# A change to a kernel

A Trainium2 kernel in raw Bass. Each change is traced through the code before it is run; then its result is given, and at the end why.

## The inputs

From the reference program:

~~~python
kernel_name = 'mk_sandwich_d1_jaxref_r4_61a4e9'
~~~

The reference program's inputs, by name, type and shape:

~~~text
L0_attn_x: float32 [8, 512, 256]
L0_attn_W_in: float32 [256, 1024]
L0_attn_b_in: float32 [1024]
L0_attn_conv_w: float32 [512, 1, 4]
L0_attn_conv_b: float32 [512]
L0_attn_W_bc: float32 [512, 1024]
L0_attn_b_bc: float32 [1024]
L0_attn_log_decay: float32 [512]
L0_attn_W_out: float32 [512, 256]
L0_attn_b_out: float32 [256]
L0_ffn_attention_mask: float32 [4, 1, 1024, 1024]
L0_ffn_position_ids: int32 [4, 1024]
L0_ffn_router_w: float32 [256, 1]
L0_ffn_router_b: float32 [1]
L0_ffn_wq: float32 [256, 256]
L0_ffn_wk: float32 [256, 256]
L0_ffn_wv: float32 [256, 256]
L0_ffn_wo: float32 [256, 256]
L0_ffn_w1: float32 [256, 1024]
L0_ffn_w2: float32 [1024, 256]
L0_ffn_ln1: float32 [256]
L0_ffn_ln2: float32 [256]
~~~

## The kernel

This version passes the check below. Parts that the changes do not touch are left out, as marked.

~~~python
from contextlib import ExitStack
import numpy as np
import concourse.bass as bass
from concourse import mybir
P = 128
NB, NT, D = 8, 512, 256
DI, TAPS = 512, 4
H, HD, F = 16, 16, 1024
NP_ROWS, S_TAB = 4, 1024
SLOTS = int(0.125 * NT)
KC = SLOTS - 1
TT = NT // P
KD, KI, KF = D // P, DI // P, F // P
PAIRS = NB // 2
# ... lines 15 to 20 left out
U32 = mybir.dt.uint32
# ... lines 22 to 24 left out
C_W, C_UNSEL, C_COS, C_SIN, C_MROW, C_OROW = D, D + 1, D + 2, D + 10, D + 18, D + 19
PAY = D + 20
# ... lines 27 to 37 left out
def shape_constants():
# ... lines 39 to 43 left out
    for b in range(NB):
# ... lines 45 to 51 left out
class Signal:
    def __init__(self, sem, events):
        self.sem, self.n, self.index = sem, len(events), {e: k + 1 for k, e in enumerate(events)}
    def at(self, rep, event=None):
        return rep * self.n + (self.index[event] if event is not None else self.n)
def began(rep):
    return not isinstance(rep, int) or rep >= 0
def build(nc, x, W_in, b_in, conv_w, conv_b, W_bc, b_bc, log_decay, W_out, b_out, mask, pos, router_w,
          router_b, wq, wk, wv, wo, w1, w2, ln1, ln2, consts, out):
    ctx = ExitStack()
    with ctx:
        def sb(name, shape, dt=F32):
            return ctx.enter_context(nc.sbuf_tensor(name, [P] + list(shape), dt))
        def semaphore(name):
            return ctx.enter_context(nc.semaphore(name))
        def signal(name, events):
            return Signal(semaphore(name), events)
        WinH, WinL = sb("WinH", [KD, 2 * DI], F32R), sb("WinL", [KD, 2 * DI], F32R)
        WbcH, WbcL = sb("WbcH", [KI, 2 * DI], F32R), sb("WbcL", [KI, 2 * DI], F32R)
        WoutH, WoutL = sb("WoutH", [KI, D], F32R), sb("WoutL", [KI, D], F32R)
        Wqkv, Wo = sb("Wqkv", [KD, 3 * D]), sb("Wo", [KD, D])
        W1, W2 = sb("W1", [KD, F]), sb("W2", [KF, D])
        K = sb("K", [K_ALL])
        ident = K[:, K_ID:K_ID + P]
        cols = sb("cols", [R_ALL])
        convw = sb("convw", [KI, TAPS])
        rw, bout, rb = sb("rw", [D]), sb("bout", [D]), sb("rb", [1])
        decay, hbin, vbias = sb("decay", [KI]), sb("hbin", [KI]), sb("vbias", [KI])
        tokc = sb("tokc", [NB, TT, TCW])
        X = sb("X", [2, TT, D])
        LNH, LNL = sb("LNH", [KD, NT], F32R), sb("LNL", [KD, NT], F32R)
        U = sb("U", [2, TAPS - 1 + NT])
        V = sb("V", [2, NT])
        S = sb("S", [2, NT])
        SH, SL = sb("SH", [KI, NT], F32R), sb("SL", [KI, NT], F32R)
        G = sb("G", [KI, NT])
        Y = sb("Y", [2, NT])
# ... lines 89 to 91 left out
        YH, YL = sb("YH", [KI, NT], F32R), sb("YL", [KI, NT], F32R)
        A = sb("A", [TT, D])
        HB = sb("HB", [TT, D])
        XR, junk = HB, HB[:, 0:2, :].rearrange("p i d -> p (i d)")
        pay = sb("pay", [2, TT, PAY])
        onehot = sb("onehot", [2, TT, SLOTS])
        tpos = sb("tpos", [NB * TT])
        stats, mv, ve, rs = sb("stats", [3, TT, 6]), sb("mv", [3, TT, 2]), sb("ve", [4, TT]), sb("rs", [4, TT])
        neg, negr = sb("neg", [3, TT]), sb("negr", [3, TT])
        half = sb("half", [TT])
        nge, tie, rank = sb("nge", [TT]), sb("tie", [TT]), sb("rank", [TT])
        big = sb("big", [7168])
# ... lines 104 to 108 left out
        GS, MR, HS, HN = carve(PAY), carve(NT), carve(D), carve(D)
# ... lines 110 to 116 left out
        KB = [KB0, AT_]
        AT = AT_.rearrange("p (h n) -> p h n", h=HP)
        HTT = AT_[:, 0:2 * D].rearrange("p (k q n) -> p k q n", k=KD, q=2)
        GE = KB0.rearrange("p (k n) -> p k n", k=KF)
        X1S, FS, OS = QK[:, 0:D], QK[:, D:2 * D], RT[:, 0:D]
# ... lines 122 to 128 stand in the diff
        mx, rden = sb("mx", [H]), sb("rden", [H])
        bhalf = half[:, 0:1]
        ang = A[:, 0, :].rearrange("p (r f) -> p r f", f=HALF)
        trn = A[:, 1, :].rearrange("p (r f) -> p r f", f=HALF)
        red = A[:, 2, :].rearrange("p (r f) -> p r f", f=HALF)
        bank = [ctx.enter_context(nc.psum_tensor(f"bank{i}", [P, 512], F32)) for i in range(8)]
        TURN, B5, B6, B7 = bank[4], bank[5], bank[6], bank[7]
        s_k, s_vec, s_win, s_wbc, s_wout, s_wb = (semaphore(n) for n in (
            "consts_in", "vectors_in", "win_in", "wbc_in", "wout_in", "wb_in"))
        x_in, xr_in, out_stored, mask_in, scattered = (semaphore(n) for n in (
            "x_in", "xr_in", "out_stored", "mask_in", "scattered"))
        set_pe = signal("set_pe", ["vectors", "positions"])
        set_act = signal("set_act", ["win", "edecay", "hbin", "wbc", "wout", "sin", "cos"])
        set_pool = signal("set_pool", ["wbc"])
        set_dve = signal("set_dve", ["half", "pos", "cols", "tokpos", "win", "pad", "vb1", "vbias", "ed1", "decay",
                                     "wout", "rows"] + [f"ang{i}" for i in range(17)]
                         + ["ln1a", "ln1b", "ln2a", "ln2b", "zero", "one0", "one1", "sczero"])
        T4, C4 = range(TT), range(KI)
        pre = signal("norm_x", [f"{k}{i}" for k in ("st", "ag") for i in T4] + ["ve", "neg"])
        roots = signal("roots", ["x", "mx"])
        x_norm = signal("x_norm", [f"{i}" for i in T4])
# ... lines 150 to 156 stand in the diff
        s_hi, s_lo = signal("s_hi", [f"{k}{c}" for c in C4 for k in ("", "r")]), signal("s_lo", [f"{c}" for c in C4])
        wbc = signal("wbc", [f"{k}{c}" for c in C4 for k in "bc"])
        b_out_ = signal("b_out", [f"{c}" for c in C4])
        ssm = signal("ssm", [f"{k}{c}" for c in C4 for k in ("scan", "c", "y")])
        y_hi, y_lo = signal("y_hi", [f"{c}" for c in C4]), signal("y_lo", [f"{c}" for c in C4])
        wout = signal("wout", [f"{i}" for i in T4])
        post = signal("post", [f"a{i}" for i in T4] + [f"{k}{i}" for k in ("as", "aa") for i in T4] + ["ave", "aneg"]
                      + [f"{k}{i}" for k in ("xs", "xg") for i in T4] + ["xve", "xneg"] + ["v1", "v2", "hve"]
                      + [f"w{i}" for i in T4] + ["wb"])
        scaled = signal("scaled", [f"{k}{i}" for k in "nhz" for i in T4])
        x1_out = signal("x1_out", ["tokc"] + [f"{k}{i}" for k in ("x1", "out") for i in T4])
        wrow = signal("wrow", [f"{i}" for i in T4])
        ranked = signal("ranked", [f"{k}{i}" for i in T4 for k in ("nge", "tie")] + ["rank", "unsel"]
                        + [f"hot{i}" for i in T4])
        bpe = signal("slots_pe", ["gather", "hnT", "maskT", "qk", "v", "mask", "qkT", "s0", "s1", "at0", "at1", "pv",
                                  "oT", "wo", "hn2T", "w1a", "w1b", "w2"])
        bact = signal("slots_act", ["gs", "hnT", "hnTT0", "hnTT1", "v00", "v01", "v10", "v11", "ms", "qT", "exp", "at0", "oT", "hn2T",
                                    "ge0", "ge1"])
        bdve = signal("slots_dve", ["idx", "st", "ag", "ve", "hs", "ss", "ssve", "hn", "mt", "r1", "r2", "r3", "q1",
                                    "q2", "kb0", "kb1", "sc0", "sc1", "max", "sub", "at1", "rden", "on", "x1s",
                                    "ss2", "ss2ve", "hn2", "x2", "ws", "ho", "f", "fst", "fag", "fve", "fn", "os"])
        bpool = signal("slots_roots", ["h", "hn", "hn2", "f"])
        x_rows = x.rearrange("b (i p) d -> b p i d", p=P)
        out_rows = out.rearrange("b (i p) d -> b p i d", p=P)
# ... lines 181 to 200 stand in the diff
            for step in ROW:
                name, k = step
                if name in BEFORE:
                    if not first:
                        do(name, t - 1, 1 - q, k)
                elif name in NEXT:
                    if not last:
                        do(name, t + 1, 1 - q, k)
                else:
                    do(name, t, q, k)
                if r is not None:
                    for n in SLOT_STEPS[q].get(step, ()):
                        do("slots", r, 0, n)
        def run_all(eng, do):
            do("pre_s", 0, 0, 0)
            do("pre_n", 0, 0, 0)
            do("turn", 0, 0, 0)
            do("turn", 0, 0, 1)
            run_row(do, 0, 0, first=True)
            run_row(do, 1, 1)
            run_row(do, 2, 0)
            with eng.Fori(1, PAIRS - 1) as p:
# ... lines 223 to 237 stand in the diff
        def _(sp):
            sp.dma_start(K[:, :], consts).then_inc(s_k, 16)
            sp.dma_start(X[:, 0], x_rows[0]).then_inc(x_in, 16)
            sp.dma_start(rawin, W_in.rearrange("(k p) n -> p k n", p=P)).then_inc(s_win, 16)
            for v, r, n in ((b_in, R_BIN, 8), (b_bc, R_BBC, 8), (conv_b, R_CB, 4), (log_decay, R_LD, 4),
# ... lines 243 to 257 left out
            def residual(t):
                if began(t - 1):
                    sp.wait_ge(ranked.sem, ranked.at(t - 1))
                sp.dma_start(XR[:, :, :], x_rows[t]).then_inc(xr_in, 16)
            def next_x(t, q):
                if began(t - 2):
# ... lines 264 to 266 left out
            def store(t):
                sp.wait_ge(x1_out.sem, x1_out.at(t))
# ... lines 269 to 273 left out
            with sp.Fori(1, PAIRS - 1) as p:
# ... lines 275 to 280 left out
            next_x(NB - 1, 1)
            store(NB - 3)
            residual(NB - 2)
            store(NB - 2)
            residual(NB - 1)
            store(NB - 1)
            sp.wait_ge(out_stored, 16 * NB)
            sp.wait_ge(scattered, 16 * PAIRS)
        @block.tensor
        def _(pe):
# ... lines 291 to 304 left out
            def turn(t, q, k):
                if k == 0:
# ... lines 307 to 309 left out
                    if not is_row(t, 1):
                        if began(t - 3):
                            pe.wait_ge(ranked.sem, ranked.at(t - 3, "tie3"))
                    if began(t - 1):
# ... lines 314 to 318 left out
                    mm = pe.transpose(TURN[:, i * P:(i + 1) * P], X[:, q, i, k * P:(k + 1) * P], ident)
                mm.then_inc(turned.sem, 1)
            def into(t, q, c, j):
                if c == 0 and j == 0:
                    pe.wait_ge(ln_hi.sem, ln_hi.at(t))
# ... lines 324 to 339 stand in the diff
            def out_of(t, q):
                pe.wait_ge(y_lo.sem, y_lo.at(t))
                b = 2 * out_pair(q)
                for i in T4:
                    if i % 2 == 0:
# ... lines 345 to 353 stand in the diff
                if c == 0 and j == 0:
                    pe.wait_ge(s_hi.sem, s_hi.at(t))
# ... lines 356 to 365 stand in the diff
                elif j == 0:
                    pe.wait_ge(b_out_.sem, b_out_.at(t, f"{c - 2}"))
                else:
                    pe.wait_ge(ssm.sem, ssm.at(t, f"c{c - 2}"))
                m = 4 * j + c
                split_product(bank[2 * b_pair(c, q) + j][:, :], WbcH, WbcL, SH, SL, KI, slice(m * P, (m + 1) * P),
                              slice(0, NT), wbc.sem, False)
            def spread(t, q):
                pe.wait_ge(post.sem, post.at(t, "wb"))
                if is_row(t, NB - 1) or is_row(t, NB - 2):
                    if began(t - 1):
                        pe.wait_ge(ranked.sem, ranked.at(t - 1))
                else:
                    pe.wait_ge(ln_lo.sem, ln_lo.at(t + 2))
                for i in T4:
                    pe.transpose(TURN[:, i * P:(i + 1) * P],
# ... lines 382 to 390 stand in the diff
                mm.then_inc(bpe.sem, 1)
            def b2(r):
                pe.wait_ge(bdve.sem, bdve.at(r, "hn"))
                for k in range(KD):
                    mm = pe.transpose(B6[:, k * P:(k + 1) * P], HN[:, k * P:(k + 1) * P], ident)
                mm.then_inc(bpe.sem, 1)
                pe.wait_ge(mask_in, r * 16 + 16)
# ... lines 398 to 400 left out
            def b3(r):
# ... lines 402 to 410 left out
                pe.wait_ge(bdve.sem, bdve.at(r, "mt"))
# ... lines 412 to 416 left out
            def b4(r):
                pe.wait_ge(bdve.sem, bdve.at(r, "q2"))
# ... lines 419 to 421 left out
            def b5(r):
                pe.wait_ge(bact.sem, bact.at(r, "qT"))
                for g in range(2):
                    pe.wait_ge(bdve.sem, bdve.at(r, f"kb{g}"))
# ... lines 426 to 429 left out
                    for q in range(2):
                        kb = KB[g].rearrange("p (q n) -> p q n", q=2)
                        mm = pe.matmul(bank[6 + g][half_rows[q], :], QT[:, g, half_rows[q]], kb[:, q, :],
                                       start=True, stop=True)
                    mm.then_inc(bpe.sem, 1)
            def b6(r):
                pe.wait_ge(bact.sem, bact.at(r, "exp"))
                for g in range(2):
                    for k in range(4):
                        hp = 4 * g + k
                        mm = pe.transpose(bank[6 + g][:, k * P:(k + 1) * P], SC[:, hp * P:(hp + 1) * P], ident)
                    mm.then_inc(bpe.sem, 1)
            def b7(r):
                pe.wait_ge(bact.sem, bact.at(r, "at0"))
                pe.wait_ge(bdve.sem, bdve.at(r, "at1"))
# ... lines 445 to 449 left out
            def b8(r):
                pe.wait_ge(bdve.sem, bdve.at(r, "on"))
# ... lines 452 to 454 left out
            def b9(r):
# ... lines 456 to 459 left out
            def b10(r):
                pe.wait_ge(bdve.sem, bdve.at(r, "hn2"))
# ... lines 462 to 464 left out
            def b11(r):
                pe.wait_ge(bact.sem, bact.at(r, "hn2T"))
                for m in range(KF):
                    for k in range(KD):
                        mm = pe.matmul(bank[6 + m // 4][:, (m % 4) * P:(m % 4 + 1) * P], W1[:, k, m * P:(m + 1) * P],
                                       HT[:, k, :], start=(k == 0), stop=(k == KD - 1))
                    if m % 4 == 3:
                        mm.then_inc(bpe.sem, 1)
            def b12(r):
                pe.wait_ge(bact.sem, bact.at(r, "ge1"))
# ... lines 475 to 481 stand in the diff
                elif name in "ug":
                    into(t, q, k, "ug".index(name))
                elif name == "out_of":
                    out_of(t, q)
                elif name in "bc":
                    bc(t, q, k, "bc".index(name))
                elif name == "spread":
                    spread(t, q)
                elif name == "slots" and k <= len(B):
                    B[k - 1](t)
            run_all(pe, do)
        @block.scalar
        def _(act):
# ... lines 495 to 497 left out
            def setup_more():
                act.wait_ge(set_dve.sem, set_dve.at(0, "cols"))
                act.activation(decay[:, :], cols[:, R_LD:R_LD + KI], ACT.Exp).then_inc(set_act.sem, 1)
                act.mul(hbin[:, :], cols[:, R_BIN + KI:R_BIN + 2 * KI], 0.5).then_inc(set_act.sem, 1)
# ... lines 502 to 509 left out
            def scale_tiles(which, dst, src, done):
                for i in T4:
                    act.activation(dst(i), src(i), ACT.Identity, bias=negr[:, which, i:i + 1],
                                   scale=rs[:, which, i:i + 1]).then_inc(done.sem, 1)
            def pre_n(t, q):
                act.wait_ge(roots.sem, roots.at(t))
                scale_tiles(0, lambda i: X[:, q, i, :], lambda i: X[:, q, i, :], x_norm)
            def post_n(t):
                act.wait_ge(roots_post.sem, roots_post.at(t, "ma"))
                scale_tiles(1, lambda i: A[:, i, :], lambda i: A[:, i, :], scaled)
            def post_h(t, q):
                act.wait_ge(roots_post.sem, roots_post.at(t, "mx1"))
                scale_tiles(2, lambda i: HB[:, i, :], lambda i: pay[:, q, i, 0:D], scaled)
            def post_z(t):
# ... lines 524 to 528 left out
            def turn(t, k):
                act.wait_ge(turned.sem, turned.at(t, f"t{k}"))
                if began(t - 1):
                    act.wait_ge(win.sem, win.at(t - 1))
                act.copy(LNH[:, k, :], TURN[:, :]).then_inc(ln_hi.sem, 1)
            def u(t, q, c):
                act.wait_ge(win.sem, win.at(t, f"u{c}"))
                if c < 2:
                    if began(t - 1):
                        act.wait_ge(s_hi.sem, s_hi.at(t - 1, f"r{c + 2}"))
                else:
# ... lines 540 to 548 stand in the diff
                if c >= 2:
                    act.wait_ge(s_lo.sem, s_lo.at(t, f"{c - 2}"))
                elif began(t - 1):
                    act.wait_ge(s_lo.sem, s_lo.at(t - 1, f"{c + 2}"))
                act.activation(S[:, c % 2, :], V[:, c % 2, :], ACT.Silu).then_inc(s_hi.sem, 1)
                if began(t - 1):
                    act.wait_ge(wbc.sem, wbc.at(t - 1))
                act.activation(SH[:, c, :], V[:, c % 2, :], ACT.Silu).then_inc(s_hi.sem, 1)
            def gate(t, q, c):
                act.wait_ge(win.sem, win.at(t, f"g{c}"))
                if is_row(t, 0) and c == 0:
# ... lines 560 to 566 stand in the diff
                if c >= 2:
                    act.wait_ge(y_lo.sem, y_lo.at(t, f"{c - 2}"))
                else:
                    if began(t - 1):
                        act.wait_ge(y_lo.sem, y_lo.at(t - 1, f"{c + 2}"))
                act.activation(Y[:, c % 2, :], bank[2 * b_pair(c, q)][:, :], ACT.Identity,
                               bias=cols[:, R_BBC + c:R_BBC + c + 1]).then_inc(b_out_.sem, 1)
            def yhi(t, c):
                act.wait_ge(ssm.sem, ssm.at(t, f"y{c}"))
                if began(t - 1):
                    act.wait_ge(wout.sem, wout.at(t - 1))
                act.copy(YH[:, c, :], Y[:, c % 2, :]).then_inc(y_hi.sem, 1)
            def b1(r):
                act.wait_ge(bpe.sem, bpe.at(r, "gather"))
                act.copy(GS, B5[:, 0:PAY]).then_inc(bact.sem, 1)
            def b2(r):
# ... lines 583 to 588 left out
            def b3(r):
# ... lines 590 to 596 left out
            def b4(r):
                act.wait_ge(bpe.sem, bpe.at(r, "qkT"))
                act.copy(QT, B5[:, 0:D].rearrange("p (k n) -> p k n", k=KD)).then_inc(bact.sem, 1)
            def b5(r):
                act.wait_ge(bdve.sem, bdve.at(r, "sub"))
                sc = SC.rearrange("p (h k) -> p h k", h=H)[:, :, 0:KC]
                act.activation(sc, sc, ACT.Exp).then_inc(bact.sem, 1)
            def b6(r):
                act.wait_ge(bpe.sem, bpe.at(r, "at0"))
                act.copy(AT[:, 0:4, :], B6[:, :].rearrange("p (h n) -> p h n", h=4)).then_inc(bact.sem, 1)
            def b7(r):
                act.wait_ge(bpe.sem, bpe.at(r, "oT"))
                act.copy(HT, B6[:, 0:D].rearrange("p (k n) -> p k n", k=KD)).then_inc(bact.sem, 1)
            def b8(r):
                act.wait_ge(bpe.sem, bpe.at(r, "hn2T"))
                act.copy(HT, B6[:, 0:D].rearrange("p (k n) -> p k n", k=KD)).then_inc(bact.sem, 1)
            def b9(r):
                for g in range(2):
# ... lines 615 to 621 stand in the diff
                    if is_row(t, 0) and k == 1:
                        setup_more()
                elif name == "u":
                    u(t, q, k)
                elif name == "g":
                    gate(t, q, k)
                elif name == "silu":
                    silu(t, k)
                elif name == "pre_n":
                    pre_n(t, q)
                elif name == "post_n":
                    post_n(t)
                elif name == "post_h":
                    post_h(t, q)
                elif name == "post_z":
                    post_z(t)
                elif name == "b":
                    bout_(t, q, k)
                elif name == "yhi":
                    yhi(t, k)
                    if is_row(t, 0) and k == 3:
                        trig()
                elif name == "slots" and k in AT_STEP:
                    AT_STEP[k](t)
            run_all(act, do)
        @block.gpsimd
        def _(pool):
            def root(which, sig, rep, event, done, root_event, mean=True):
                pool.wait_ge(sig.sem, sig.at(rep, event))
                pool.tensor_tensor(rs[:, which, :], ve[:, which, :], half[:, :], ALU.pow).then_inc(done.sem, 1)
                if mean:
                    pool.wait_ge(done.sem, done.at(rep, root_event))
                    pool.tensor_tensor(negr[:, which, :], neg[:, which, :], rs[:, which, :], ALU.mult).then_inc(done.sem, 1)
# ... lines 655 to 663 left out
            def post_a(t, q):
                if q == 0 and not is_row(t, 0):
                    if began((t // 2 if isinstance(t, int) else pair[0]) - 1):
                        pool.wait_ge(bpe.sem, bpe.at((t // 2 if isinstance(t, int) else pair[0]) - 1, "gather"))
# ... lines 668 to 670 left out
                pool.tensor_copy(pay[:, q, :, C_COS:PAY], tokc[:, t, :, :]).then_inc(x1_out.sem, 1)
                root(1, post, t, "aneg", roots_post, "a")
            def post_n(t, q):
                pool.wait_ge(xr_in, t * 16 + 16)
                for i in T4:
                    pool.wait_ge(scaled.sem, scaled.at(t, f"n{i}"))
                    pool.tensor_tensor(pay[:, q, i, 0:D], A[:, i, :], XR[:, i, :], ALU.add).then_inc(x1_out.sem, 1)
            def post_z(t, q):
                for i in T4:
                    pool.wait_ge(scaled.sem, scaled.at(t, f"z{i}"))
                    pool.tensor_tensor(A[:, i, :], A[:, i, :], pay[:, q, i, 0:D], ALU.add).then_inc(x1_out.sem, 1)
            pair = [None]
            def broot(r, event):
                pool.wait_ge(bdve.sem, bdve.at(r, event))
                pool.tensor_tensor(brs[:, :], bve[:, :], bhalf, ALU.pow).then_inc(bpool.sem, 1)
# ... lines 686 to 699 stand in the diff
                    root(0, pre, t, "neg", roots, "x")
                elif name == "turn" and k == 1 and is_row(t, 0):
                    setup_pool()
                elif name == "silu":
                    slo(t, k)
                elif name == "yhi":
                    ylo(t, k)
                elif name == "post_a":
                    post_a(t, q)
                elif name == "post_n":
                    post_n(t, q)
                elif name == "post_x":
                    root(2, post, t, "xneg", roots_post, "x1")
                    root(3, post, t, "hve", roots_post, "h", mean=False)
                elif name == "post_z":
                    post_z(t, q)
                elif name == "slots":
                    if k == 1:
                        pair[0] = t + 1
                        b1(t)
                    elif k == 9:
                        broot(t, "ss2ve")
                    elif k == 13:
                        b13(t)
            pool.wait_ge(set_dve.sem, set_dve.at(0, "half"))
            run_all(pool, do)
        @block.vector
        def _(dve):
# ... lines 728 to 735 left out
            def setup_first():
# ... lines 737 to 739 left out
                dve.wait_ge(set_act.sem, set_act.at(0, "win"))
                setup(dve.tensor_tensor(WinL[:, :, :], rawin, WinH[:, :, :].bitcast(F32), ALU.subtract))
                setup(dve.memset(U[:, :, 0:TAPS - 1], 0.0))
                setup(dve.tensor_tensor(vbias[:, :], cols[:, R_BIN:R_BIN + KI], convw[:, :, TAPS - 1], ALU.mult))
                setup(dve.tensor_tensor(vbias[:, :], vbias[:, :], cols[:, R_CB:R_CB + KI], ALU.add))
# ... lines 745 to 753 left out
            def setup_tokens():
                last_row = tpos[:, (NP_ROWS - 1) * TT:NP_ROWS * TT].unsqueeze(1)
                rest = tpos[:, NP_ROWS * TT:].rearrange("p (b i) -> p b i", i=TT)
                setup(dve.tensor_copy(rest, last_row.to_broadcast([P, NB - NP_ROWS, TT])))
                pb = tpos[:, :].unsqueeze(2).to_broadcast([P, NB * TT, HALF])
                fb = K[:, K_INV:K_INV + HALF].unsqueeze(1).to_broadcast([P, NB * TT, HALF])
# ... lines 760 to 769 left out
                setup(dve.tensor_copy(tokc[:, :, :, C_MROW - C_COS],
                                      K[:, K_MROW:K_MROW + NB * TT].rearrange("p (b i) -> p b i", i=TT)))
                setup(dve.tensor_copy(tokc[:, :, :, C_OROW - C_COS],
                                      K[:, K_OROW:K_OROW + NB * TT].rearrange("p (b i) -> p b i", i=TT)))
# ... lines 774 to 786 left out
            def statistics(which, sig, t, tag, src, eps, name, x1=False):
                for i in T4:
                    if x1:
                        dve.wait_ge(x1_out.sem, x1_out.at(t, f"x1{i}"))
                    dve.bn_stats(stats[:, which, i, :], src(i)).then_inc(sig.sem, 1)
                dve.wait_ge(sig.sem, sig.at(t, f"{tag[0]}3"))
                carry()
                for i in T4:
                    dve.bn_aggr(mv[:, which, i, :], stats[:, which, i, :]).then_inc(sig.sem, 1)
                dve.wait_ge(sig.sem, sig.at(t, f"{tag[1]}3"))
                dve.tensor_scalar(ve[:, which, :], mv[:, which, :, 1], eps, None, ALU.add).then_inc(sig.sem, 1)
                dve.tensor_scalar(neg[:, which, :], mv[:, which, :, 0], -1.0, None, ALU.mult).then_inc(sig.sem, 1)
            def pre_s(t, q):
                dve.wait_ge(x_in, t * 16 + 16)
                statistics(0, pre, t, ("st", "ag"), lambda i: X[:, q, i, :], 1e-5, "ve")
            def turn(t, k):
                dve.wait_ge(ln_hi.sem, ln_hi.at(t, f"k{k}"))
                dve.tensor_tensor(LNL[:, k, :], TURN[:, :], LNH[:, k, :].bitcast(F32), ALU.subtract).then_inc(ln_lo.sem, 1)
            def convolve(t, c):
                for j in range(TAPS - 1):
                    if j == 0:
                        dve.wait_ge(u_out.sem, u_out.at(t, f"v{c}"))
                    else:
                        dve.wait_ge(conv.sem, conv.at(t, f"{c}{j - 1}"))
                    dve.scalar_tensor_tensor(V[:, c % 2, :], U[:, c % 2, j:j + NT], convw[:, c, j:j + 1],
                                             V[:, c % 2, :], ALU.mult, ALU.add).then_inc(conv.sem, 1)
            def scan(t, c):
                dve.wait_ge(b_out_.sem, b_out_.at(t, f"{c}"))
                dve.tensor_tensor_scan(Y[:, c % 2, :], decay[:, c:c + 1].to_broadcast([P, NT]), Y[:, c % 2, :], 0.0,
                                       ALU.mult, ALU.add).then_inc(ssm.sem, 1)
            def c_and_gate(t, q, c):
                dve.wait_ge(wbc.sem, wbc.at(t, f"c{c}"))
                dve.wait_ge(ssm.sem, ssm.at(t, f"scan{c}"))
                dve.scalar_tensor_tensor(Y[:, c % 2, :], bank[2 * b_pair(c, q) + 1][:, :],
                                         cols[:, R_BBC + KI + c:R_BBC + KI + c + 1], Y[:, c % 2, :],
                                         ALU.add, ALU.mult).then_inc(ssm.sem, 1)
                dve.wait_ge(g_out.sem, g_out.at(t, f"g{c}"))
                dve.wait_ge(ssm.sem, ssm.at(t, f"c{c}"))
                dve.scalar_tensor_tensor(Y[:, c % 2, :], G[:, c, :], 1.0, Y[:, c % 2, :],
                                         ALU.add, ALU.mult).then_inc(ssm.sem, 1)
            def post_a(t, q):
                if is_row(t, 0):
                    dve.wait_ge(set_act.sem, set_act.at(0, "cos"))
                if began(t - 1):
                    dve.wait_ge(out_stored, (t - 1) * 16 + 16)
                for i in T4:
                    if i % 2 == 0:
                        dve.wait_ge(wout.sem, wout.at(t, f"{i + 1}"))
                    dve.tensor_tensor(A[:, i, :], bank[2 * out_pair(q) + i // 2][:, (i % 2) * D:(i % 2 + 1) * D], bout[:, :],
# ... lines 836 to 838 left out
            def post_x(t, q):
# ... lines 840 to 844 left out
                dve.wait_ge(post.sem, post.at(t, "v2"))
                dve.tensor_scalar(ve[:, 3, :], ve[:, 3, :], 1e-5, None, ALU.add).then_inc(post.sem, 1)
            def post_h(t, q):
                for i in T4:
                    dve.wait_ge(scaled.sem, scaled.at(t, f"h{i}"))
                    dve.tensor_tensor_reduce(out=A[:, i, :], in0=HB[:, i, :], in1=rw[:, :], scale=1.0, scalar=0.0,
                                             op0=ALU.mult, op1=ALU.add, accum_out=rank[:, i:i + 1]).then_inc(post.sem, 1)
                dve.wait_ge(post.sem, post.at(t, "w3"))
                dve.tensor_scalar(pay[:, q, :, C_W], rank[:, :], rb[:, 0:1], None, ALU.add).then_inc(post.sem, 1)
            def rank_(t, q, half_):
# ... lines 855 to 858 left out
                for i in (2 * half_, 2 * half_ + 1):
                    if i:
                        dve.wait_ge(ranked.sem, ranked.at(t, f"tie{i - 1}"))
                    dve.tensor_scalar(junk[:, :], TURN[:, :], w(i), None, ALU.is_ge, ALU.add,
                                      accum_out=nge[:, i:i + 1]).then_inc(ranked.sem, 1)
                    dve.wait_ge(ranked.sem, ranked.at(t, f"nge{i}"))
                    n = NT - P * i
                    dve.scalar_tensor_tensor(junk[:, 0:n], TURN[:, P * i:NT], w(i), K[:, K_TRI:K_TRI + n],
                                             ALU.is_equal, ALU.mult, accum_out=tie[:, i:i + 1]).then_inc(ranked.sem, 1)
                if half_ == 1:
                    dve.wait_ge(ranked.sem, ranked.at(t, "tie3"))
                    dve.tensor_tensor(rank[:, :], nge[:, :], tie[:, :], ALU.subtract).then_inc(ranked.sem, 1)
                    dve.tensor_scalar(pay[:, q, :, C_UNSEL], nge[:, :], float(KC), None, ALU.is_gt).then_inc(ranked.sem, 1)
                    dve.wait_ge(ranked.sem, ranked.at(t, "rank"))
                    for i in T4:
                        dve.tensor_scalar(onehot[:, q, i, :], K[:, K_IOTA:K_IOTA + SLOTS], rank[:, i:i + 1], None,
                                          ALU.is_equal).then_inc(ranked.sem, 1)
            def link(ins, r, event):
                ins.then_inc(bdve.sem, 1)
# ... lines 878 to 884 stand in the diff
                link(dve.bn_aggr(bmv[:, :], bst[:, :]), r, "ag")
                link(dve.tensor_scalar(bve[:, :], bmv[:, 1:2], 1e-5, None, ALU.add), r, "ve")
                dve.wait_ge(bpool.sem, bpool.at(r, "h"))
                link(dve.tensor_scalar(HS, GS[:, 0:D], bmv[:, 0:1], brs[:, 0:1], ALU.subtract, ALU.mult), r, "hs")
                link(dve.tensor_scalar(bss[:, :], bmv[:, 1:2], brs[:, 0:1], brs[:, 0:1], ALU.mult, ALU.mult), r, "ss")
                link(dve.tensor_scalar(bve[:, :], bss[:, :], 1e-6, None, ALU.add), r, "ssve")
                dve.wait_ge(bpool.sem, bpool.at(r, "hn"))
                link(dve.tensor_scalar(HN, HS, brs[:, 0:1], None, ALU.mult), r, "hn")
            def rms(r, src, ss, hn):
                link(dve.tensor_tensor_reduce(out=HN, in0=src, in1=src, scale=1.0, scalar=0.0, op0=ALU.mult,
                                              op1=ALU.add, accum_out=bss[:, :]), r, ss)
                link(dve.tensor_scalar(bve[:, :], bss[:, :], 1.0 / D, 1e-6, ALU.mult, ALU.add), r, ss + "ve")
                dve.wait_ge(bpool.sem, bpool.at(r, hn))
                link(dve.tensor_scalar(HN, src, brs[:, 0:1], None, ALU.mult), r, hn)
            def b2(r):
                dve.wait_ge(bpe.sem, bpe.at(r, "maskT"))
                link(dve.tensor_copy(MT, B7[:, :].rearrange("p (k n) -> p k n", k=TT)), r, "mt")
            def b3(r):
# ... lines 903 to 906 left out
                cos = GS[:, C_COS:C_COS + HALF]
                sin = GS[:, C_SIN:C_SIN + HALF].unsqueeze(1).to_broadcast([P, 2 * H, HALF])
                cos4 = cos.unsqueeze(1).unsqueeze(1).to_broadcast([P, 2 * H, 2, HALF])
                link(dve.tensor_tensor(o4, x4, cos4, ALU.mult), r, "r1")
                link(dve.tensor_tensor(r4[:, :, 0, :], x4[:, :, 1, :], sin, ALU.mult), r, "r2")
                link(dve.tensor_tensor(r4[:, :, 1, :], x4[:, :, 0, :], sin, ALU.mult), r, "r3")
                link(dve.tensor_tensor(o4[:, :, 0, :], o4[:, :, 0, :], r4[:, :, 0, :], ALU.subtract), r, "q1")
                link(dve.tensor_tensor(o4[:, :, 1, :], o4[:, :, 1, :], r4[:, :, 1, :], ALU.add), r, "q2")
            def b4(r):
# ... lines 916 to 918 left out
                for g in range(2):
                    kt = B5[:, (2 + g) * P:(3 + g) * P].rearrange("p (q n) -> p q n", q=2).unsqueeze(2) \
                        .to_broadcast([P, 2, 8, SLOTS])
                    dve.tensor_tensor(KB[g].rearrange("p (q h n) -> p q h n", q=2, h=8), kt, head,
                                      ALU.mult).then_inc(bdve.sem, 1)
            def b5(r):
                sc = SC.rearrange("p (h k) -> p h k", h=H)[:, :, 0:KC]
                dve.wait_ge(bact.sem, bact.at(r, "ms"))
                for g in range(2):
                    dve.wait_ge(bpe.sem, bpe.at(r, f"s{g}"))
                    s = bank[6 + g][:, :].rearrange("p (h k) -> p h k", h=8)[:, :, 0:KC]
                    m = MS[:, 0:KC].unsqueeze(1).to_broadcast([P, 8, KC])
                    dve.scalar_tensor_tensor(sc[:, 8 * g:8 * g + 8, :], s, HD ** -0.5, m, ALU.mult,
                                             ALU.add).then_inc(bdve.sem, 1)
                dve.wait_ge(bdve.sem, bdve.at(r, "sc1"))
                link(dve.tensor_reduce(mx[:, :], sc, AX.X, ALU.max), r, "max")
                link(dve.tensor_tensor(sc, sc, mx[:, :].unsqueeze(2).to_broadcast([P, H, KC]), ALU.subtract), r, "sub")
            def b6(r):
                dve.wait_ge(bpe.sem, bpe.at(r, "at1"))
                dve.tensor_copy(AT[:, 4:8, :], B7[:, :].rearrange("p (h n) -> p h n", h=4)).then_inc(bdve.sem, 1)
            def b7(r):
                dve.wait_ge(bpe.sem, bpe.at(r, "pv"))
                o = B5[:, 0:H * VW].rearrange("p (h e) -> p h e", e=VW)
                link(dve.reciprocal(rden[:, :], o[:, :, HD]), r, "rden")
                link(dve.tensor_tensor(HN.rearrange("p (h e) -> p h e", e=HD), o[:, :, 0:HD],
                                       rden[:, :].unsqueeze(2).to_broadcast([P, H, HD]), ALU.mult), r, "on")
            def b9(r):
                dve.wait_ge(bpe.sem, bpe.at(r, "wo"))
                link(dve.tensor_tensor(X1S, B5[:, 0:D], HS, ALU.add), r, "x1s")
                rms(r, X1S, "ss2", "hn2")
            def b12(r):
                dve.wait_ge(bpe.sem, bpe.at(r, "w2"))
                link(dve.tensor_tensor(X1S, B5[:, 0:D], X1S, ALU.add), r, "x2")
                link(dve.tensor_tensor(bws[:, :], GS[:, C_W:C_W + 1], K[:, K_SEL:K_SEL + 1], ALU.mult), r, "ws")
                link(dve.tensor_scalar(FS, HS, GS[:, C_UNSEL:C_UNSEL + 1], None, ALU.mult), r, "ho")
                link(dve.scalar_tensor_tensor(FS, X1S, bws[:, 0:1], FS, ALU.mult, ALU.add), r, "f")
                dve.bn_stats(bst[:, :], FS).then_inc(bdve.sem, 1)
                dve.wait_ge(bdve.sem, bdve.at(r, "fst"))
                carry()
                link(dve.bn_aggr(bmv[:, :], bst[:, :]), r, "fag")
                link(dve.tensor_scalar(bve[:, :], bmv[:, 1:2], 1e-5, None, ALU.add), r, "fve")
            def b13(r):
                dve.wait_ge(bpool.sem, bpool.at(r, "f"))
                link(dve.tensor_scalar(FS, FS, bmv[:, 0:1], brs[:, 0:1], ALU.subtract, ALU.mult), r, "fn")
                dve.tensor_tensor(OS, FS, GS[:, 0:D], ALU.add).then_inc(bdve.sem, 1)
            def b14(r):
                dve.wait_ge(scattered, r * 16 + 16)
            AT_STEP = {1: b1, 2: b2, 3: b3, 4: b4, 5: b5, 6: b6, 7: b7, 9: b9, 12: b12, 13: b13, 14: b14}
            pair = [None]
            def do(name, t, q, k):
                if name == "pre_s":
                    pre_s(t, q)
                    if is_row(t, 0):
                        setup_first()
                elif name == "turn":
                    turn(t, k)
                    if is_row(t, 1) and k == 1:
                        setup_tokens()
                elif name == "u":
                    convolve(t, k)
                    if is_row(t, 0) and k == 3:
                        setup_more()
                elif name == "b":
                    if is_row(t, 1) and k == 0:
                        setup_slots()
                    scan(t, k)
                elif name == "c":
                    c_and_gate(t, q, k)
                elif name == "post_a":
                    post_a(t, q)
                elif name == "post_x":
                    post_x(t, q)
                elif name == "post_h":
                    post_h(t, q)
                elif name == "rank":
                    rank_(t, q, k)
                elif name == "slots" and k in AT_STEP:
                    AT_STEP[k](t)
# ... lines 997 to 1013 left out
~~~

## The check

Each version is built for the chip and then run in the instruction-level simulator with its race detector on. The run must end, and the outputs must be finite and agree with the reference within bounds. A version can fail by a data race, a semaphore race, a deadlock, NaN or inf, wrong values, a read of memory that it has not written, or a refusal by the build. The simulator fills memory that was never written with NaN and refuses most reads of bytes that still belong to an earlier tile.

## Change 1, to the kernel above

~~~diff
--- before.py
+++ after.py
@@ -122,7 +122,7 @@
         rawin = big[:, 0:2048].rearrange("p (k n) -> p k n", k=KD)
         rawbc = big[:, 2048:6144].rearrange("p (k n) -> p k n", k=KI)
         rawout = big[:, 6144:7168].rearrange("p (k n) -> p k n", k=KI)
-        idx = sb("idx", [2], U32)
+        idx = sb("idx", [2, 2], U32)
         bst, bmv, bve, brs, bss, bws = (sb("bst", [6]), sb("bmv", [2]), sb("bve", [1]), sb("brs", [1]),
                                         sb("bss", [1]), sb("bws", [1]))
         spare = sb("spare", [2])
@@ -150,7 +150,7 @@
         roots_post = signal("roots_post", ["a", "ma", "x1", "mx1", "h"])
         turned = signal("turned", ["t0", "t1"])
         ln_hi, ln_lo = signal("ln_hi", ["k0", "k1"]), signal("ln_lo", ["k0", "k1"])
-        win = signal("win", [f"{k}{c}" for c in C4 for k in "ug"])
+        win = signal("win", ["u0", "u1", "g0", "u2", "g1", "u3", "g2", "g3"])
         u_out = signal("u_out", [f"{k}{c}" for c in C4 for k in "uv"])
         g_out = signal("g_out", [f"g{c}" for c in C4])
         conv = signal("conv", [f"{c}{j}" for c in C4 for j in range(TAPS - 1)])
@@ -181,20 +181,22 @@
         mask_rows = mask.rearrange("b o s (h c) -> (b o s h) c", c=NT)
         out_flat = out.rearrange("b n d -> (b n) d")
         block = ctx.enter_context(nc.Block())
-        def u_pair(c, q):
-            return (c + q) % 2
+        INTO = [("u", 0), ("u", 1), ("g", 0), ("u", 2), ("g", 1), ("u", 3), ("g", 2), ("g", 3)]
+        def into_bank(c, q, which):
+            n = INTO.index((which, c))
+            return 2 * ((n // 2 + q) % 2) + n % 2
         def out_pair(q):
             return 1 - q
         def b_pair(c, q):
             return (c + 1 + q) % 2
-        ROW = [("u", 0), ("g", 0), ("u", 1), ("g", 1), ("silu", 0), ("u", 2), ("g", 2), ("silu", 1), ("pre_s", 0),
-               ("u", 3), ("g", 3), ("silu", 2), ("out_of", 0), ("silu", 3), ("pre_n", 0), ("post_a", 0),
+        ROW = [("u", 0), ("u", 1), ("g", 0), ("silu", 0), ("u", 2), ("g", 1), ("silu", 1), ("u", 3), ("g", 2), ("g", 3),
+               ("silu", 2), ("out_of", 0), ("silu", 3), ("pre_s", 0), ("pre_n", 0), ("post_a", 0),
                ("b", 0), ("post_n", 0), ("c", 0), ("turn", 0), ("b", 1), ("post_x", 0), ("yhi", 0), ("c", 1),
-               ("turn", 1), ("post_h", 0), ("b", 2), ("post_z", 0), ("spread", 0), ("yhi", 1), ("c", 2), ("rank", 0),
-               ("b", 3), ("yhi", 2), ("rank", 1), ("c", 3), ("yhi", 3)]
-        SLOT_STEPS = {1: {("g", 0): (1,), ("g", 2): (2,), ("out_of", 0): (3,), ("b", 0): (4,), ("b", 1): (5,),
+               ("turn", 1), ("post_h", 0), ("b", 2), ("post_z", 0), ("yhi", 1), ("c", 2), ("spread", 0),
+               ("b", 3), ("rank", 0), ("yhi", 2), ("c", 3), ("rank", 1), ("yhi", 3)]
+        SLOT_STEPS = {1: {("u", 2): (1,), ("g", 3): (2,), ("out_of", 0): (3,), ("b", 0): (4,), ("b", 1): (5,),
                           ("c", 1): (6,), ("b", 2): (7,), ("c", 2): (8,), ("b", 3): (9,), ("c", 3): (10,)},
-                      0: {("u", 1): (11,), ("g", 2): (12,), ("out_of", 0): (13,), ("c", 1): (14,)}}
+                      0: {("u", 2): (11,), ("g", 3): (12,), ("out_of", 0): (13,), ("c", 1): (14,)}}
         NEXT = ("pre_s", "pre_n", "turn")
         BEFORE = ("out_of", "post_a", "post_n", "post_x", "post_h", "post_z", "spread", "rank")
         def run_row(do, t, q, r=None, first=False, last=False):
@@ -223,15 +225,20 @@
                 run_row(do, p * 2 + 1, 1, r=p - 1)
                 run_row(do, p * 2 + 2, 0, r=p - 1)
             run_row(do, NB - 1, 1, r=PAIRS - 2, last=True)
-            for name, k in [("out_of", 0), ("slots", 11), ("post_a", 0), ("post_n", 0), ("slots", 12), ("post_x", 0),
-                            ("post_h", 0), ("spread", 0), ("slots", 13), ("post_z", 0), ("rank", 0), ("rank", 1),
-                            ("slots", 14)]:
-                if name == "slots":
-                    do(name, PAIRS - 2, 0, k)
+            for step in [("out_of", 0), ("slots", 11), ("post_a", 0), ("post_n", 0), ("post_x", 0), ("post_h", 0),
+                         ("spread", 0), ("post_z", 0), ("rank", 0), ("rank", 1), ("slots", 12), ("slots", 13)]:
+                if step[0] == "slots":
+                    do("slots", PAIRS - 2, 0, step[1])
                 else:
-                    do(name, NB - 1, 1, k)
-            for n in range(1, 14):
+                    do(step[0], NB - 1, 1, step[1])
+            for n in (1, 2):
                 do("slots", PAIRS - 1, 0, n)
+            do("slots", PAIRS - 2, 0, 14)
+            for n in range(3, 14):
+                do("slots", PAIRS - 1, 0, n)
+        def idx_of(r, which):
+            last = 1 if isinstance(r, int) and r == PAIRS - 1 else 0
+            return idx[:, last, which:which + 1] if which is not None else idx[:, last, :]
         def is_row(t, n):
             return isinstance(t, int) and t == n
         @block.sync
@@ -324,16 +331,20 @@
                     pe.wait_ge(ln_lo.sem, ln_lo.at(t))
                     if is_row(t, 0):
                         pe.wait_ge(set_dve.sem, set_dve.at(0, "win"))
-                b = 2 * u_pair(c, q) + j
-                if c < 2:
-                    if j == 0 and began(t - 1):
-                        pe.wait_ge(b_out_.sem, b_out_.at(t - 1, f"{c + 2}"))
-                    elif j == 1 and began(t - 1):
-                        pe.wait_ge(ssm.sem, ssm.at(t - 1, f"c{c + 2}"))
-                elif j == 0:
-                    pe.wait_ge(u_out.sem, u_out.at(t, f"v{c - 2}"))
+                n = INTO.index(("ug"[j], c))
+                if n < 4:
+                    if began(t - 1):
+                        if n % 2 == 0:
+                            pe.wait_ge(b_out_.sem, b_out_.at(t - 1, f"{2 + n // 2}"))
+                        else:
+                            pe.wait_ge(ssm.sem, ssm.at(t - 1, f"c{2 + n // 2}"))
                 else:
-                    pe.wait_ge(g_out.sem, g_out.at(t, f"g{c - 2}"))
+                    before, c_before = INTO[n - 4]
+                    if before == "u":
+                        pe.wait_ge(u_out.sem, u_out.at(t, f"v{c_before}"))
+                    else:
+                        pe.wait_ge(g_out.sem, g_out.at(t, f"g{c_before}"))
+                b = into_bank(c, q, "ug"[j])
                 m = 4 * j + c
                 split_product(bank[b][:, :], WinH, WinL, LNH, LNL, KD, slice(m * P, (m + 1) * P),
                               slice(0, NT), win.sem, False)
@@ -345,9 +356,9 @@
                         if is_row(t, NB - 1):
                             pe.wait_ge(ssm.sem, ssm.at(t, "c2"))
                         elif i == 0:
-                            pe.wait_ge(u_out.sem, u_out.at(t + 1, "v2"))
+                            pe.wait_ge(g_out.sem, g_out.at(t + 1, "g1"))
                         else:
-                            pe.wait_ge(g_out.sem, g_out.at(t + 1, "g2"))
+                            pe.wait_ge(u_out.sem, u_out.at(t + 1, "v3"))
                     split_product(bank[b + i // 2][:, (i % 2) * D:(i % 2 + 1) * D], WoutH, WoutL, YH, YL, KI,
                                   slice(0, D), slice(i * P, (i + 1) * P), wout.sem, True)
             def bc(t, q, c, j):
@@ -356,10 +367,8 @@
                     pe.wait_ge(s_lo.sem, s_lo.at(t))
                     if is_row(t, 0):
                         pe.wait_ge(set_pool.sem, set_pool.at(0, "wbc"))
-                if c == 0 and j == 0:
-                    pe.wait_ge(u_out.sem, u_out.at(t, "v3"))
-                elif c == 0:
-                    pe.wait_ge(g_out.sem, g_out.at(t, "g3"))
+                if c == 0:
+                    pe.wait_ge(g_out.sem, g_out.at(t, "g3" if j else "g2"))
                 elif c == 1:
                     if began(t - 1):
                         pe.wait_ge(post.sem, post.at(t - 1, "a3" if j else "a1"))
@@ -382,9 +391,9 @@
                                  pay[:, q, i, C_W:C_W + 1].to_broadcast([P, P]), ident).then_inc(wrow.sem, 1)
             half_rows = [slice(0, 64), slice(64, 128)]
             def b1(r):
-                pe.wait_ge(x1_out.sem, x1_out.at(r * 2 + 1, "x13"))
-                pe.wait_ge(ranked.sem, ranked.at(r * 2 + 1))
                 for q in range(2):
+                    pe.wait_ge(x1_out.sem, x1_out.at(r * 2 + q, "x13"))
+                    pe.wait_ge(ranked.sem, ranked.at(r * 2 + q))
                     for i in T4:
                         mm = pe.matmul(B5[half_rows[q], 0:PAY], onehot[:, q, i, :], pay[:, q, i, :],
                                        start=(i == 0), stop=(i == TT - 1))
@@ -475,7 +484,9 @@
                 for m in range(KF):
                     mm = pe.matmul(B5[:, 0:D], GE[:, m, :], W2[:, m, :], start=(m == 0), stop=(m == KF - 1))
                 mm.then_inc(bpe.sem, 1)
-            B = [b1, b2, b3, b4, b5, b6, b7, b8, b9, b10, b11, b12]
+            def b13(r):
+                pe.wait_ge(bdve.sem, bdve.at(r, "x2"))
+            B = [b1, b2, b3, b4, b5, b6, b7, b8, b9, b10, b11, b12, b13]
             def do(name, t, q, k):
                 if name == "turn":
                     turn(t, q, k)
@@ -540,9 +551,9 @@
                     act.wait_ge(s_hi.sem, s_hi.at(t, f"r{c - 2}"))
                 if is_row(t, 0) and c == 0:
                     act.wait_ge(set_dve.sem, set_dve.at(0, "vbias"))
-                act.activation(U[:, c % 2, TAPS - 1:], bank[2 * u_pair(c, q)][:, :], ACT.Identity,
+                act.activation(U[:, c % 2, TAPS - 1:], bank[into_bank(c, q, "u")][:, :], ACT.Identity,
                                bias=cols[:, R_BIN + c:R_BIN + c + 1]).then_inc(u_out.sem, 1)
-                act.activation(V[:, c % 2, :], bank[2 * u_pair(c, q)][:, :], ACT.Identity, bias=vbias[:, c:c + 1],
+                act.activation(V[:, c % 2, :], bank[into_bank(c, q, "u")][:, :], ACT.Identity, bias=vbias[:, c:c + 1],
                                scale=convw[:, c, TAPS - 1:TAPS]).then_inc(u_out.sem, 1)
             def silu(t, c):
                 act.wait_ge(conv.sem, conv.at(t, f"{c}2"))
@@ -560,7 +571,7 @@
                     act.wait_ge(set_act.sem, set_act.at(0, "hbin"))
                 if began(t - 1):
                     act.wait_ge(ssm.sem, ssm.at(t - 1, f"y{c}"))
-                act.activation(G[:, c, :], bank[2 * u_pair(c, q) + 1][:, :], ACT.Tanh, bias=hbin[:, c:c + 1],
+                act.activation(G[:, c, :], bank[into_bank(c, q, "g")][:, :], ACT.Tanh, bias=hbin[:, c:c + 1],
                                scale=0.5).then_inc(g_out.sem, 1)
             def bout_(t, q, c):
                 act.wait_ge(wbc.sem, wbc.at(t, f"b{c}"))
@@ -615,7 +626,9 @@
                     act.wait_ge(bpe.sem, bpe.at(r, "w1a" if g == 0 else "w1b"))
                     act.activation(GE[:, 4 * g:4 * g + 4, :], bank[6 + g][:, :].rearrange("p (h n) -> p h n", h=4),
                                    ACT.Gelu_apprx_tanh).then_inc(bact.sem, 1)
-            AT_STEP = {1: b1, 2: b2, 3: b3, 4: b4, 5: b5, 6: b6, 8: b7, 10: b8, 11: b9}
+            def b13(r):
+                act.wait_ge(bdve.sem, bdve.at(r))
+            AT_STEP = {1: b1, 2: b2, 3: b3, 4: b4, 5: b5, 6: b6, 8: b7, 10: b8, 11: b9, 13: b13}
             def do(name, t, q, k):
                 if name == "turn":
                     turn(t, k)
@@ -686,14 +699,14 @@
             def b1(r):
                 broot(r, "ve")
                 pool.indirect_dma_start(MR, None, mask_rows,
-                                        bass.IndirectOffsetOnAxis(ap=idx[:, 0:1], axis=0)).then_inc(mask_in, 16)
+                                        bass.IndirectOffsetOnAxis(ap=idx_of(r, 0), axis=0)).then_inc(mask_in, 16)
                 broot(r, "ssve")
             def b13(r):
                 broot(r, "fve")
                 pool.wait_ge(bdve.sem, bdve.at(r, "os"))
                 pool.wait_ge(out_stored, (r * 2 + 1) * 16 + 16)
                 pool.tensor_tensor(spare[:, 1:2], bhalf, bhalf, ALU.mult)
-                pool.indirect_dma_start(out_flat, bass.IndirectOffsetOnAxis(ap=idx[:, 1:2], axis=0),
+                pool.indirect_dma_start(out_flat, bass.IndirectOffsetOnAxis(ap=idx_of(r, 1), axis=0),
                                         OS, None).then_inc(scattered, 16)
             def do(name, t, q, k):
                 if name == "pre_s":
@@ -878,7 +891,7 @@
                 dve.wait_ge(bdve.sem, bdve.at(r, event))
             def b1(r):
                 dve.wait_ge(bact.sem, bact.at(r, "gs"))
-                link(dve.tensor_copy(idx[:, :], GS[:, C_MROW:C_OROW + 1]), r, "idx")
+                link(dve.tensor_copy(idx_of(r, None), GS[:, C_MROW:C_OROW + 1]), r, "idx")
                 dve.bn_stats(bst[:, :], GS[:, 0:D]).then_inc(bdve.sem, 1)
                 dve.wait_ge(bdve.sem, bdve.at(r, "st"))
                 carry()
~~~

### Trace

1. The hunks in order.
   - `idx` grows from [P,2] to [P,2,2] U32.
   - The `win` event order changes.
   - `u_pair` becomes `INTO`/`into_bank` over banks 0 to 3. `ROW` and `SLOT_STEPS` are reordered.
   - The tail interleaves slots 12, 13, then 1, 2 of pair 3, then 14 of pair 2. `idx_of` is new.
   - PE `into` gets new bank waits. `out_of` and `bc` wait on other `g_out`/`u_out` events.
   - `b1` on PE waits per q. PE `b13` is new and waits on `x2`.
   - ACT `u`/`gate` read `into_bank`. ACT `b13` is new and waits on all of `bdve` for r.
   - Pool and DVE take `idx` through `idx_of`.

2. Event order against issue order. `win` lists u0,u1,g0,u2,g1,u3,g2,g3. `ROW` on PE gives u0, u1, g0, u2, g1, u3, g2, g3, so each count names its own product. `u_out` stays u0..u3 and `g_out` g0..g3 in ACT's order. `silu` runs 0..3, matching `s_hi`. `ssm` remains scan, c, y per c.

3. Banks for q=0 by `2 * ((n // 2 + q) % 2) + n % 2`: u0=0, u1=1, g0=2, u2=3, g1=0, u3=1, g2=2, g3=3. For q=1 the pairs swap. Is each reuse guarded? g1 waits v0, u3 waits v1, g2 waits g0 and g3 waits v2, through `INTO[n - 4]`. Each names the former occupant of the same bank, and a v count includes the earlier u read.

4. Entry from the previous row. Row t-1 has q'=1-q, so `b_pair(2,q')` = (3+1-q)%2 = q and `b_pair(3,q')` = 1-q. n=0 and 1 use pair q: the even bank waits `b_out` 2 and the odd one `ssm` c2. n=2 and 3 use pair 1-q: `b_out` 3 and c3. Even banks held the b product, read by ACT, and odd ones the c product, read by DVE. They match.

5. `out_of(t-1)` inside row t uses `out_pair(1-q)` = q, the pair of n=4 (g1, even) and n=5 (u3, odd). The new waits are g1 for i=0 and v3 for i=2, which is right. For row 7 the pair is 0, and `b_pair(2,1)`=1·(4%2)=0 is guarded by `ssm` c2.

6. `bc` c=0 uses pair 1-q, that is g2 and g3; the wait is `"g3" if j else "g2"`. c=1 uses pair q, guarded by `a1`/`a3` of the previous row's post. In row 0 that guard is absent: do the reads of g1 and u3 precede? g1 precedes g2 on the same counter, already awaited. Bank 1 holds u3; `bc` c=0 waits for all of `s_hi`, whose last silu waits `conv` 32, which waits `v3`. The chain runs through semaphores, so bank 1 is free.

7. Buffers U and V by c%2. u0 and u1 fill both halves. u2 waits `r0`, and silu0 stands before it in `ROW`; u3 waits `r1`, and silu1 stands before it. Those silus waited for the last convolution step, so U is read out as well. silu2 waits `s_lo` 0: Pool issues slo0 before slot 1, so a slow slot chain cannot hold it in a cycle. silu3 waits `s_lo` 1, after Pool's `b1`, which needs only DVE `b1`, itself fed by PE and ACT `b1` after u2. No cycle.

8. Second half of the row. bout 2 waits `y_lo` 0 and bout 3 waits `y_lo` 1; yhi0 and yhi1 stand before them, and Pool's post_z before yhi1 needs ACT's post_z, also earlier. PE `spread` after c2 waits `wb`, produced by post_h before b2. Its other wait, `ln_lo.at(t + 2)`, belongs to the turn issued earlier in the same row. rank 0 follows spread. The next row's turn waits `tie3` of t-3: argument 3 waits row 0, ranked during row 1. TURN stays ordered.

9. pre_s moved after silu3. DVE writes `stats`, Pool `root(0)`, then ACT pre_n waits `roots`; all engines walk this order. The loader's waits in `next_x` are left out and cannot be checked further.

10. Slots. Slot 1 at u2 of row 2r+3 still precedes `post_a(2r+2)`, which waits `gather`, and `pair[0]` is set before it. PE `b1` now waits x13 and ranked of row 2r, then of 2r+1, before the matching half. For r=3: rows 6 and 7. `onehot` and `pay` of each q are complete then. Could the earlier start hit B5 while `x2` still reads it? PE `b13` waits `x2` of the former pair, which closes it; for r=0 there is no former pair.

11. The new waits for deadlock. In row q=0, slot 13 follows silu2. ACT waits for `os` of r. DVE reaches `b13` after `b12`, fed by PE `b12` and ACT `ge1` from slot 11, all earlier; Pool's `broot(r, "fve")` needs only `fve`. DVE's conv 3 already has its u3. PE `b13` waits only `x2`. Pool waits `out_stored` for row 2r+1, long since handed to SP. Neither added function increments anything, so counts stand.

12. The tail by hand. After rank 1 of row 7: slots 12, 13 (r=2), 1, 2 (r=3), 14 (r=2), 3..13. GS is rewritten by ACT `b1(3)`: `os(2)` was the last GS reader and ACT waited for it. `brs` is rewritten by Pool after `ve(3)`, which follows DVE's `fn(2)`. HS and HN are DVE writes after `gs`. Banks 6 and 7 were read by ge1, awaited by PE `b12(2)`. MR is its own carve.

13. Is the scatter of pair 2 still reading while pair 3 starts? It reads `idx[:,0,1]` and OS = `RT[:, 0:D]`. `idx_of(3, None)` writes `idx[:,1,:]`; `idx_of(2, 1)` takes row 0, since 2 is not PAIRS-1. In the loop r is no int, so row 0 is reused, but `b14` waits `scattered` before the next `b1`. RT is rewritten by DVE `b3(3)`, behind `b14(2)`. Whether HT, AT_ or MT overlaps RT stands in left-out carve lines; nothing printed suggests it.

14. DRAM: the scatters of 2 and 3 stay ordered by `b14`, and `scattered` reaches 64 at `sp.wait_ge`. `scatter(3)` waits out_stored 128. The slice [P,1] of `idx` has the old form. Growth is 8 bytes per partition; the SBUF total is high but `K_ALL` is not printed, so it cannot be formed.

15. Weighing: no fault was found in printed lines. The riskiest new access is pair 3's index write and GS refill beside the in-flight scatter of pair 2, closed by `idx[:, last, :]` and `act.wait_ge(bdve.sem, bdve.at(r))`. Residual doubt lies in the unseen carve lines. The forecast is that the version passes.

Verdict before the run: it passes the check (chance of passing: 84 in 100).

### Result

The version passed the check.

## Why change 1 passed

A near version failed with a data race:

~~~text
RaceCondition: Single-core race (core 0)
WRITE(big) without proper synchronization with prior op READ(big) which is DVE instruction #859, but this WRITE is only synchronized with DVE instructions through #858.
Prior Instruction I-5014 : DVE TensorTensor wait:S[slots_dve]>=100 out=[dt.float32@bws_set:[[1, 128], [1, 1]]] in=[dt.float32@big_set+256:[[7168, 128], [1, 1]], dt.float32@K_set+784:[[785, 128], [1, 1]]] op=AluOpType.mult  update:S[slots_dve]++1
Current Instruction I-2937 : ACT TensorCopy wait:S[slots_pe]>=55 out=[dt.float32@big_set:[[7168, 128], [1, 276]]] in=[dt.float32@bank5_set:[[512, 128], [1, 276]]]  update:S[slots_act]++1
~~~

From that version to this one:

~~~diff
--- before.py
+++ after.py
@@ -627,5 +627,7 @@
                     act.activation(GE[:, 4 * g:4 * g + 4, :], bank[6 + g][:, :].rearrange("p (h n) -> p h n", h=4),
                                    ACT.Gelu_apprx_tanh).then_inc(bact.sem, 1)
-            AT_STEP = {1: b1, 2: b2, 3: b3, 4: b4, 5: b5, 6: b6, 8: b7, 10: b8, 11: b9}
+            def b13(r):
+                act.wait_ge(bdve.sem, bdve.at(r))
+            AT_STEP = {1: b1, 2: b2, 3: b3, 4: b4, 5: b5, 6: b6, 8: b7, 10: b8, 11: b9, 13: b13}
             def do(name, t, q, k):
                 if name == "turn":
~~~

The easiest place to break is the new tail. It runs slots 12 and 13 of pair 2 after `("rank", 1)` of row 7, then slot 1 of pair 3, where ACT overwrites `GS` inside `big`. PE `b1` still waits for `ranked` of row 7, but DVE now issues those increments before its `b12` and `b13` of pair 2. In the old tail slots 12 and 13 stood before `("rank", 0)`, so that wait covered the `GS` readers.

ACT's new `b13`, `act.wait_ge(bdve.sem, bdve.at(r))`, restores the cover: at r=2 it needs 3·36 = 108, the count of `os`, the last `GS` reader.

The near version lacked only this function and its `AT_STEP` entry. Its message shows ACT writing 276 columns (`PAY`) after `slots_pe` 3·18+1 = 55, the gather of pair 3. The unordered read is the DVE product into `bws`, which waits `slots_dve` 2·36+28 = 100, the `x2` event of pair 2. "Only synchronized ... through #858" fits PE's `b13`, which waits for `x2` and protects `B5`, but not the later `GS` reads. The rule comes from the code and the message: an overwrite by another engine needs a wait that covers every earlier reader.

The trace in hindsight. The forecast was right. Step 12 decided it: "`os(2)` was the last GS reader and ACT waited for it". The event list bears this out, with `os` the 36th of 36. Step 10 rightly limits PE's `b13` to `B5`, and step 15 names the `GS` refill and the line that closes it. Steps 12 and 13 rest partly on left-out carve lines, and step 13 also on the left-out head of DVE `b3`; step 9 leaves `next_x` unseen. The pass settles these doubts for the simulator's schedule; a run on a chip is not run.

To carry over. When a tail is reordered so that one pair's last slots come after the step whose semaphore used to gate the next pair, list every reader of each reused buffer and check that the writer's waits reach the last of them, not merely the one that frees a PSUM bank.
